# WKV attention, depthwise convolution, top-two expert mixture and GELU bottleneck layers

A Trainium2 kernel in raw Bass, and a series of changes to it. Each change is traced through the code, then its result is given.

The kernel runs a batch of sequences through a software pipeline: `body(g, f, b, a, n)` handles five consecutive sequences at different stages, with unrolled passes before and after a `Fori` loop. Each engine has its own instruction stream, and counting semaphores wrapped in `Signal` order them, where `at(seq, n)` is the n-th increment of a sequence. The printed loops imply `H` = 2, `NT` = 4, `NG` = 4, `EPG` = 2 and `NE` = 8. For the expert mixture the tensor engine fills `pe`, the scalar engine writes the activated groups into the eight slots of `ye`, and the vector engine adds them, weighted by `rw`, into `comb`. The tensor engine then transposes `comb` tile by tile, the scalar engine copies the result into `combt`, and the remaining layers follow.

## The inputs

The reference program's inputs, by name, type and shape:

~~~text
L0_attn_x: float32 [16, 512, 256]
L0_attn_time_decay: float32 [256]
L0_attn_time_first: float32 [256]
L0_attn_time_mix_k: float32 [1, 1, 256]
L0_attn_time_mix_v: float32 [1, 1, 256]
L0_attn_time_mix_r: float32 [1, 1, 256]
L0_attn_Wk: float32 [256, 256]
L0_attn_Wv: float32 [256, 256]
L0_attn_Wr: float32 [256, 256]
L0_attn_Wo: float32 [256, 256]
L0_ffn_dw_kernel: float32 [256, 1, 3]
L0_ffn_dw_bias: float32 [256]
L0_ffn_pw_w: float32 [256, 256]
L0_ffn_pw_b: float32 [256]
L0_ffn_router_w: float32 [8, 256]
L0_ffn_router_b: float32 [8]
L0_ffn_expert_w: float32 [8, 256, 256]
L0_ffn_expert_b: float32 [8, 256]
L0_ffn_out_w: float32 [256, 256]
L0_ffn_out_b: float32 [256]
L0_ffn_norm_w: float32 [256]
L0_ffn_ff_down_w: float32 [64, 256]
L0_ffn_ff_down_b: float32 [64]
L0_ffn_ff_up_w: float32 [256, 64]
L0_ffn_ff_up_b: float32 [256]
~~~

## The kernel

This version passes the check below. Parts that the changes do not touch are left out, as marked.

~~~python
from contextlib import ExitStack
import concourse.bass as bass
from concourse import mybir
F32 = mybir.dt.float32
F16 = mybir.dt.float16
AX_X = mybir.AxisListType.X
ALU = mybir.AluOpType
ACT = mybir.ActivationFunctionType
P = 128
NEG_INF = -1e38
LN_EPS = 1e-5
RMS_EPS = 1e-6
WSCALE = 64.0
VECS = ["time_decay", "time_first", "mix_k", "mix_v", "mix_r", "conv0", "conv1", "conv2", "conv_b", "pw_b"]
class Signal:
    def __init__(self, sem, per):
        self.sem, self.per = sem, per
    def at(self, seq, n=None):
        return self.per * seq + (self.per if n is None else n)
    def rises(self, seq, n):
        value = self.at(seq, n)
        return not isinstance(value, int) or value > 0
def build(nc, x, vecs, w_attn, w_pw, w_router, w_expert, w_out, w_down, w_up, b_rows, b_down, norm_w, out):
    B, T, C = x.shape
    H = C // P
    NT = T // P
    NE = w_router.shape[1]
    HID = w_down.shape[1]
    NG = NE * C // T
    EPG = NE // NG
    RB, UB, OB = NE * C, NE * C + NE, NE * C + NE + C
    NROW = OB + C
    NV = len(VECS)
    with ExitStack() as ctx:
        def sb(name, shape, dt=F32):
            return ctx.enter_context(nc.sbuf_tensor(name, shape, dt))
        def ps(name, shape):
            return ctx.enter_context(nc.psum_tensor(name, shape, F32))
        def sig(name, per):
            return Signal(ctx.enter_context(nc.semaphore(name)), per)
# ... lines 41 to 52 left out
        wul = sb("wul", [HID + 2, C], F16)
        wrout = sb("wrout", [P, H, NE])
        wrh = sb("wrh", [P, H, NE], F16)
        wrl = sb("wrl", [P, H, NE], F16)
        weh = sb("weh", [P, H, NE * C], F16)
        wel = sb("wel", [P, H, NE * C], F16)
        BP = 8
        bias = sb("bias", [BP, NROW // BP])
# ... lines 61 to 67 left out
        ident16 = sb("ident16", [P, P], F16)
        rank = sb("rank", [P, NT, NE])
        minus_half = sb("minus_half", [P, NT])
        sqrt_c = sb("sqrt_c", [P, NT])
# ... lines 72 to 112 left out
        x1l = sb("x1l", [P, H, T], F16)
        lg = sb("lg", [P, NT, NE])
        lg2 = sb("lg2", [P, NT, NE])
        hit = sb("hit", [P, 2, NT, NE])
        top = sb("top", [P, 2, NT])
        first = sb("first", [P, 2, NT])
        gap = sb("gap", [P, NT])
        th = sb("th", [P, NT])
        w12 = sb("w12", [P, 2, NT])
        sel = sb("sel", [P, 2, NT, NE])
        rw = sb("rw", [P, NT, NE])
        NY = 8
        ye = sb("ye", [P, NY, T])
        wstage = ye[:].rearrange("p (h y) t -> p h (y t)", h=H)
        comb = sb("comb", [P, NT, C])
        combt = sb("combt", [P, H, T])
        sq = sb("sq", [P, C])
# ... lines 130 to 178 left out
        wo_done = sig("wo_done", 2)
        xres_in = sig("xres_in", 16)
        x2_ready = sig("x2_ready", 2)
        stats2 = sig("stats2", NT)
        moments2 = sig("moments2", 7)
        rstd2_ready = sig("rstd2_ready", 4)
        xn2_ready = sig("xn2_ready", NT)
        t2_done = sig("t2_done", 2)
        xt2_ready = sig("xt2_ready", 2)
        tap_ready = sig("tap_ready", 2)
        conv = sig("conv", 4)
        pw_done = sig("pw_done", 2)
        s1_ready = sig("s1_ready", 2)
        x1_ready = sig("x1_ready", 2)
        x1h_ready = sig("x1h_ready", 2)
        x1l_ready = sig("x1l_ready", 2)
        routed = sig("routed", 1)
        logits_read = sig("logits_read", 1)
        picks = sig("picks", 11)
        route = sig("route", 5)
        tanh_ready = sig("tanh_ready", 1)
        expert_done = sig("expert_done", NT * NG)
        ye_ready = sig("ye_ready", NT * NG)
        combined = sig("combined", NT * NE)
        t3_done = sig("t3_done", NT)
        combt_ready = sig("combt_ready", NT)
        moe_done = sig("moe_done", 2)
        ms_ready = sig("ms_ready", NT)
        rms_ready = sig("rms_ready", 6)
        h_ready = sig("h_ready", NT)
        xh_ready = sig("xh_ready", 1)
        x2t_ready = sig("x2t_ready", 1)
        t4_done = sig("t4_done", 2)
        ht_ready = sig("ht_ready", 2)
        down_done = sig("down_done", 1)
        ffg_ready = sig("ffg_ready", 1)
        ffh_ready = sig("ffh_ready", 2)
        ffl_ready = sig("ffl_ready", 1)
        up_done = sig("up_done", 2)
        y_ready = sig("y_ready", 2)
        stored = sig("stored", 16)
        x_tok = x.rearrange("b (t p) c -> b p t c", p=P)
        out_tok = out.rearrange("b (t p) c -> b p t c", p=P)
        WKV_AT = {3: 5, 5: 6, 7: 7, 8: 8, 10: 9}
        EARLY_CONST = 5
        BIAS_CONST = 6
        DVE_CONST = BIAS_CONST + 3
        def on(seq):
            return not isinstance(seq, int) or 0 <= seq < B
        def is_first(seq):
            return isinstance(seq, int) and seq == 0
        def dram_seq(ap, seq):
            return ap[bass.ds(seq, 1)].rearrange("a p t c -> p (a t) c")
        def schedule(eng, body, between={}):
            for g in range(-4, 1):
                body(g, g + 1, g + 2, g + 3, g + 4)
                if g in between:
                    between[g]()
            with eng.Fori(1, B - 5) as g:
                body(g, g + 1, g + 2, g + 3, g + 4)
            for g in range(B - 5, B):
                body(g, g + 1, g + 2, g + 3, g + 4)
        block = ctx.enter_context(nc.Block())
        @block.sync
        def _(sp):
            halves = lambda w: w.rearrange("(h p) c -> p h c", p=P)
            sp.dma_start(xa[:], dram_seq(x_tok, 0)).then_inc(x_in.sem, 16)
            sp.dma_start(vec[:], vecs).then_inc(vecs_in.sem, 16)
            for h in range(H):
                sp.dma_start(wstage[:, h], w_expert[h * P:(h + 1) * P, :]).then_inc(stage_in[h].sem, 16)
            sp.dma_start(wa[:], w_attn.rearrange("m (h p) c -> p m h c", p=P)).then_inc(attn_w_in.sem, 16)
            sp.dma_start(wpw[:], halves(w_pw)).then_inc(small_w_in.sem, 16)
            sp.dma_start(wrout[:], halves(w_router)).then_inc(small_w_in.sem, 16)
            sp.dma_start(wout[:], halves(w_out)).then_inc(small_w_in.sem, 16)
            for part in (slice(0, HID), slice(HID, 2 * HID)):
                sp.dma_start(wdown[:, :, part], halves(w_down)).then_inc(small_w_in.sem, 16)
                sp.dma_start(wup[part, :], w_up).then_inc(small_w_in.sem, 16)
# ... lines 256 to 272 left out
            def gather_biases():
                sp.wait_ge(dve_const.sem, BIAS_CONST)
                sp.wait_ge(pool_const.sem, pool_const.per)
                for row, part in ((0, bias_h), (1, bias_l)):
                    for c0, c1 in ((0, OB), (OB, NROW)):
                        sp.dma_start(brow[row:row + 1, c0:c1].rearrange("a (p k) -> a p k", p=BP),
                                     part[:, c0 // BP:c1 // BP]).then_inc(brow_in.sem, 16)
                sp.wait_ge(brow_in.sem, 16 * 4)
                sp.dma_start(wul[HID:HID + 2, :], brow[0:2, UB:UB + C]).then_inc(brow_in.sem, 16)
# ... lines 282 to 284 left out
        def _(pool):
# ... lines 286 to 296 left out
            nc.gpsimd.memset(brow[:], 0.0).then_inc(pool_const.sem, 1)
            for e in range(NE):
                ins = nc.gpsimd.memset(rank[:, :, e:e + 1], float(NE - e))
            ins.then_inc(pool_const.sem, 1)
            pool.wait_ge(pool_const.sem, pool_const.per - 2)
# ... lines 302 to 327 left out
            def inverse_rms(seq, i):
                t = slice(2 * i, 2 * i + 2)
                pool.wait_ge(ms_ready.sem, ms_ready.at(seq, 2 * i + 2))
                if on(seq - 1):
# ... lines 332 to 338 left out
            def body(g, f, b, a, n):
                if on(g):
                    inverse_rms(g, 1)
                if on(n):
                    rstd(n, st1, mo1, pw1, rstd1, shift1, stats1, moments1, rstd1_ready, xn1_ready)
                if on(b):
                    rstd(b, st2, mo2, pw2, rstd2, shift2, stats2, moments2, rstd2_ready, xn2_ready)
                if on(f):
                    inverse_rms(f, 0)
            schedule(pool, body)
        @block.tensor
        def _(te):
            def transpose_all(src, done):
                for h in range(H):
                    for t in range(NT):
                        mm = nc.tensor.transpose(pt[:, h, t * P:(t + 1) * P], src[:, t, h * P:(h + 1) * P], ident[:])
                    mm.then_inc(done.sem, 1)
            def product(dst, weight, m, src, done):
                for h in range(H):
                    mm = nc.tensor.matmul(dst, weight[:, h, m * P:(m + 1) * P], src[:, h, :],
                                          start=h == 0, stop=h == H - 1)
                mm.then_inc(done.sem, 1)
            def body(g, f, b, a, n):
                draining = on(f) and not on(a)
                def experts(t, groups=range(NG)):
                    tok = slice(t * P, (t + 1) * P)
                    for grp in groups:
                        i = t * NG + grp
                        if ye_ready.rises(f, i - 1):
                            te.wait_ge(ye_ready.sem, ye_ready.at(f, i - 1))
                        dst, cols = pe[:, i % 2, :], slice(grp * T, (grp + 1) * T)
                        nc.tensor.matmul(dst, ones2[:], brow[:, cols], start=True, stop=False)
                        for h in range(H):
                            nc.tensor.matmul(dst, x1h[:, h, tok], weh[:, h, cols], start=False, stop=False)
                            nc.tensor.matmul(dst, x1h[:, h, tok], wel[:, h, cols], start=False, stop=False)
                            mm = nc.tensor.matmul(dst, x1l[:, h, tok], weh[:, h, cols], start=False, stop=h == H - 1)
                        mm.then_inc(expert_done.sem, 1)
                def turn_combined(seq, t):
                    te.wait_ge(combined.sem, combined.at(seq, NE * (t + 1)))
                    if t < 2:
                        if on(n):
                            te.wait_ge(xt1_ready.sem, xt1_ready.at(n, t + 1))
                        if on(g):
                            te.wait_ge(ffg_ready.sem, ffg_ready.at(g))
                        if t == 1 and on(b):
                            te.wait_ge(xt2_ready.sem, xt2_ready.at(b, 2))
                    else:
                        te.wait_ge(combt_ready.sem, combt_ready.at(seq, t - 1))
                        if on(seq + 1):
                            te.wait_ge(xt2_ready.sem, xt2_ready.at(seq + 1, t - 1))
                    for h in range(H):
                        mm = nc.tensor.transpose(pt[:, t % 2, h * P:(h + 1) * P], comb[:, t, h * P:(h + 1) * P],
                                                 ident[:])
                    mm.then_inc(t3_done.sem, 1)
                def mix_out(seq, i):
                    if on(seq + 1):
                        te.wait_ge(x2_ready.sem, x2_ready.at(seq + 1, i + 1))
                    if on(seq - 1):
                        te.wait_ge(y_ready.sem, y_ready.at(seq - 1, i + 1))
                    for t in range(2 * i, 2 * i + 2):
                        tok = slice(t * P, (t + 1) * P)
                        te.wait_ge(combt_ready.sem, combt_ready.at(seq, t + 1))
                        dst = po[:, i, t % 2, :]
# ... lines 402 to 409 left out
                def turn_front():
                    te.wait_ge(xn1_ready.sem, xn1_ready.at(n))
                    if on(g):
                        te.wait_ge(ffg_ready.sem, ffg_ready.at(g))
                    if on(a):
                        te.wait_ge(xt1_ready.sem, xt1_ready.at(a))
                    if on(f):
                        te.wait_ge(xt2_ready.sem, xt2_ready.at(f))
                    transpose_all(xn1, t1_done)
# ... lines 419 to 430 left out
                def turn_proj():
                    te.wait_ge(xn2_ready.sem, xn2_ready.at(b))
                    if on(f):
                        te.wait_ge(combt_ready.sem, combt_ready.at(f, 1))
                    if on(n):
                        te.wait_ge(xt1_ready.sem, xt1_ready.at(n))
                    transpose_all(xn2, t2_done)
                def pointwise(half):
                    te.wait_ge(conv.sem, conv.at(f))
                    if on(a):
                        te.wait_ge(tr_ready.sem, tr_ready.at(a, half + 1))
                    else:
                        te.wait_ge(logits_read.sem, logits_read.at(g))
                        if on(b):
                            te.wait_ge(tr_ready.sem, tr_ready.at(b, half + 1))
                    product(pk[:, half, :], wpw, half, cv, pw_done)
# ... lines 447 to 478 left out
                if draining:
                    pointwise(1)
                if on(b) and not on(f):
                    project()
                if on(a):
                    te.wait_ge(mixed.sem, mixed.at(a))
                    for half in range(H):
                        te.wait_ge(v_ready.sem, v_ready.at(a, half + 1))
                        product(pk[:, half, :], wa[:, 2], half, xr, kvr_done)
                if on(f) and not draining:
                    pointwise(0)
                if on(g):
# ... lines 491 to 496 left out
                    transpose_all(hh, t4_done)
                if on(f) and not draining:
                    pointwise(1)
                if on(g):
# ... lines 501 to 504 left out
                    mm.then_inc(down_done.sem, 1)
                if on(b) and on(f):
                    project()
                if on(f):
# ... lines 509 to 516 left out
                    for t in range(NT):
                        tok = slice(t * P, (t + 1) * P)
                        dst = pk[:, 0, t * NE:(t + 1) * NE]
                        nc.tensor.matmul(dst, ones2[:], brow[:, RB:RB + NE], start=True, stop=False)
                        for h in range(H):
                            nc.tensor.matmul(dst, x1h[:, h, tok], wrh[:, h, :], start=False, stop=False)
# ... lines 523 to 544 left out
            def for_attention():
                te.wait_ge(attn_w_in.sem, 16)
            def for_projection():
                te.wait_ge(dve_const.sem, 1)
            def for_pointwise():
                te.wait_ge(small_w_in.sem, small_w_in.per)
# ... lines 551 to 554 left out
        def _(act):
# ... lines 556 to 558 left out
            def body(g, f, b, a, n):
                draining = on(f) and not on(a)
                def fade(m, h):
                    act.wait_ge(xt1_ready.sem, xt1_ready.at(n, h + 1))
                    if on(a):
                        act.wait_ge(kvr_done.sem, kvr_done.at(a, H * (m + 1)))
                    act.activation((xk, xv, xr)[m][:, h, :], xt1[:, h, 0:T], ACT.Identity,
                                   scale=keep[:, m, h:h + 1]).then_inc(faded[m].sem, 1)
                def pointwise_silu(h):
                    act.wait_ge(pw_done.sem, pw_done.at(f, h + 1))
                    if on(g):
                        act.wait_ge(x1l_ready.sem, x1l_ready.at(g))
                    act.activation(x1[:, h, :], pk[:, h, :], ACT.Silu, bias=vec[:, 9, h:h + 1]).then_inc(s1_ready.sem, 1)
                def normalise(seq, src, rs, shift, dst, rstd_ready, ready, turned, tiles):
                    act.wait_ge(rstd_ready.sem, rstd_ready.at(seq))
                    if on(seq - 1):
                        act.wait_ge(turned.sem, turned.at(seq - 1))
                    for t in tiles:
                        act.activation(dst[:, t, :], src[:, t, :], ACT.Identity, scale=rs[:, t:t + 1],
                                       bias=shift[:, t:t + 1]).then_inc(ready.sem, 1)
                def normalise_front(tiles):
                    normalise(n, xa, rstd1, shift1, xn1, rstd1_ready, xn1_ready, t1_done, tiles)
                def normalise_proj(tiles):
                    normalise(b, x2, rstd2, shift2, xn2, rstd2_ready, xn2_ready, t2_done, tiles)
                def silus(t, groups):
                    for grp in groups:
                        i = t * NG + grp
                        act.wait_ge(expert_done.sem, expert_done.at(f, i + 1))
                        if combined.rises(f, EPG * (i + 1 - NY)):
                            act.wait_ge(combined.sem, combined.at(f, EPG * (i + 1 - NY)))
                        act.activation(ye[:, i % NY, :], pe[:, i % 2, :], ACT.Silu,
                                       scale=1.0 / WSCALE).then_inc(ye_ready.sem, 1)
                def copy_combined(seq, t):
                    act.wait_ge(t3_done.sem, t3_done.at(seq, t + 1))
                    if on(seq - 1):
                        act.wait_ge(moe_done.sem, moe_done.at(seq - 1))
                    act.copy(combt[:, :, t * P:(t + 1) * P],
                             pt[:, t % 2, 0:C].rearrange("p (h k) -> p h k", h=H)).then_inc(combt_ready.sem, 1)
                def squares(seq, i):
                    act.wait_ge(moe_done.sem, moe_done.at(seq, i + 1))
                    if on(seq - 1):
                        act.wait_ge(rms_ready.sem, rms_ready.at(seq - 1))
                    for t in range(2 * i, 2 * i + 2):
                        if ms_ready.rises(seq, t):
                            act.wait_ge(ms_ready.sem, ms_ready.at(seq, t))
                        act.activation(sq[:], po[:, i, t % 2, :], ACT.Square,
                                       accum_out=ms[:, t:t + 1]).then_inc(ms_ready.sem, 1)
                def reciprocal():
                    act.wait_ge(wkv.sem, wkv.at(b, 6))
                    act.activation(den[:], den[:], ACT.Ln, bias=one[:, 0:1]).then_inc(ln_ready.sem, 1)
                    act.wait_ge(ln_ready.sem, ln_ready.at(b))
                    act.activation(den[:], den[:], ACT.Exp, scale=-1.0).then_inc(rec_ready.sem, 1)
                def copy_k():
                    for h in range(H):
                        act.wait_ge(kvr_done.sem, kvr_done.at(a, h + 1))
                        if on(b):
                            act.wait_ge(diffs.sem, diffs.at(b))
                        act.copy(kk[:, h, :], pk[:, h, :]).then_inc(k_ready.sem, 1)
                def copy_v():
                    for h in range(H):
                        act.wait_ge(kvr_done.sem, kvr_done.at(a, H + h + 1))
                        if on(b):
                            act.wait_ge(wkv.sem, wkv.at(b))
                        act.copy(vv[:, h, :], pk[:, h, :]).then_inc(v_ready.sem, 1)
                def exponentials():
                    act.wait_ge(diffs.sem, diffs.at(a, 1))
                    for h in range(H):
                        act.activation(fd[:, h, :], fd[:, h, :], ACT.Exp, bias=decay[:, h:h + 1]).then_inc(e1_ready.sem, 1)
                    act.wait_ge(diffs.sem, diffs.at(a, 2))
                    act.activation(gd[:], gd[:], ACT.Exp).then_inc(e2_ready.sem, 1)
                def tanh_r():
                    for h in range(H):
                        act.wait_ge(kvr_done.sem, kvr_done.at(a, 2 * H + h + 1))
                        if on(b):
                            act.wait_ge(wkv.sem, wkv.at(b))
                        act.activation(tr[:, h, :], pk[:, h, :], ACT.Tanh, scale=0.5).then_inc(tr_ready.sem, 1)
                def sigma():
                    act.wait_ge(diffs.sem, diffs.at(a, 3))
                    for h in range(H):
                        act.activation(sd[:, h, :], sd[:, h, :], ACT.Sigmoid, bias=neg_first[:, h:h + 1],
                                       scale=-1.0).then_inc(sg_ready.sem, 1)
                def copy_front():
                    for h in range(H):
                        act.wait_ge(t1_done.sem, t1_done.at(n, h + 1))
                        if on(a):
                            act.wait_ge(mixed.sem, mixed.at(a))
                        act.copy(xt1[:, h, 1:1 + T], pt[:, h, :]).then_inc(xt1_ready.sem, 1)
                def copy_proj():
                    for h in range(H):
                        act.wait_ge(t2_done.sem, t2_done.at(b, h + 1))
                        if on(f):
                            act.wait_ge(x1_ready.sem, x1_ready.at(f, h + 1))
                        act.copy(xt2[:, h, 2:2 + T], pt[:, h, :]).then_inc(xt2_ready.sem, 1)
                def first_tap():
                    for h in range(H):
                        act.wait_ge(xt2_ready.sem, xt2_ready.at(b, h + 1))
                        if on(f):
                            act.wait_ge(pw_done.sem, pw_done.at(f))
                        act.activation(cv[:, h, :], xt2[:, h, 2:2 + T], ACT.Identity, bias=vec[:, 8, h:h + 1],
                                       scale=vec[:, 7, h:h + 1]).then_inc(tap_ready.sem, 1)
                if on(n) and not on(f):
                    if on(a):
                        act.preload_act_table_set("natural_log_exp_and_others")
# ... lines 662 to 679 left out
                    for m in (1, 2):
                        for h in range(H):
                            fade(m, h)
                    return
                if (on(b) or on(a)) and not draining:
                    act.preload_act_table_set("natural_log_exp_and_others")
                if on(a):
                    copy_k()
                if on(g):
                    copy_combined(g, 2)
                if on(b) and not draining:
                    reciprocal()
                if draining:
# ... lines 693 to 715 left out
                if on(a):
                    sigma()
                if on(f) and not draining:
                    act.preload_act_table_set("silu_and_others")
                if on(f):
# ... lines 721 to 730 left out
                    act.wait_ge(down_done.sem, down_done.at(g))
                    if on(g - 1):
                        act.wait_ge(ffl_ready.sem, ffl_ready.at(g - 1))
                        act.wait_ge(up_done.sem, up_done.at(g - 1))
                    act.activation(ffg[:], pt[:, 0, :], ACT.Gelu, bias=bdown[:, 0:1]).then_inc(ffg_ready.sem, 1)
                    act.wait_ge(ffg_ready.sem, ffg_ready.at(g))
                    act.copy(ffs[:], ffg[:]).then_inc(ffh_ready.sem, 1)
                    act.copy(ffh[0:HID, :], ffg[0:HID, :]).then_inc(ffh_ready.sem, 1)
                if on(f):
                    act.wait_ge(x2_ready.sem, x2_ready.at(f))
                    if on(g):
                        act.wait_ge(xh_ready.sem, xh_ready.at(g))
                    act.copy(x2t[:], x2[:]).then_inc(x2t_ready.sem, 1)
                    act.preload_act_table_set("silu_and_others")
                    silus(0, (0, 1))
                    act.wait_ge(route.sem, route.at(f, 1))
                    if on(g):
                        act.wait_ge(route.sem, route.at(g))
                    act.activation(th[:], gap[:], ACT.Tanh, scale=0.5 / WSCALE).then_inc(tanh_ready.sem, 1)
                    for i in range(2, 6):
                        silus(i // NG, (i % NG,))
                        if on(n):
                            normalise_front((i - 2,))
                    silus(1, (2,))
                if on(n):
                    copy_front()
                if on(f):
                    silus(1, (3,))
                    if on(n):
                        fade(0, 0)
                    copy_combined(f, 0)
                    silus(2, (0,))
                    if on(n):
                        fade(0, 1)
                    for i in range(1, NG + 1):
                        silus(2 + i // NG, (i % NG,))
                        if on(b):
                            normalise_proj((i - 1,))
                    silus(3, (1,))
                if on(b):
                    copy_proj()
                if on(f):
                    if on(n):
                        fade(2, 0)
                    silus(3, (2,))
                    copy_combined(f, 1)
                if on(b):
                    first_tap()
                if on(f):
                    if on(n):
                        fade(1, 0)
                        fade(1, 1)
                        fade(2, 1)
                    silus(3, (3,))
                    squares(f, 0)
            def for_feed_forward():
                act.wait_ge(small_w_in.sem, small_w_in.per)
            schedule(act, body, {-2: for_feed_forward})
        @block.vector
        def _(dve):
            v = nc.vector
            dve.wait_ge(vecs_in.sem, 16)
# ... lines 793 to 824 left out
            def expert_parts():
                for h in range(H):
                    dve.wait_ge(stage_in[h].sem, stage_in[h].per)
                    v.tensor_scalar(weh[:, h, :], wstage[:, h], WSCALE, None, ALU.mult).then_inc(weh_ready.sem, 1)
                    dve.wait_ge(weh_ready.sem, h + 1)
                    v.scalar_tensor_tensor(out=wel[:, h, :], in0=wstage[:, h], scalar=WSCALE, in1=weh[:, h, :],
                                           op0=ALU.mult, op1=ALU.subtract).then_inc(wel_ready.sem, 1)
            def body(g, f, b, a, n):
                def wkv_step(i):
                    if i == 0:
                        dve.wait_ge(e2_ready.sem, e2_ready.at(a))
                        dve.wait_ge(v_ready.sem, v_ready.at(a))
                        v.tensor_tensor(ev[:], gd[:], vv[:], ALU.mult).then_inc(wkv.sem, 1)
                    elif i in (1, 2):
                        h = i - 1
                        dve.wait_ge(e1_ready.sem, e1_ready.at(a, h + 1))
                        dve.wait_ge(wkv.sem, wkv.at(a, 1))
                        v.tensor_tensor_scan(aa[:, h, 1:1 + T], fd[:, h, :], ev[:, h, :], 0.0, ALU.mult,
                                             ALU.add).then_inc(wkv.sem, 1)
                    elif i in (3, 4):
                        h = i - 3
                        v.tensor_tensor_scan(bb[:, h, 1:1 + T], fd[:, h, :], gd[:, h, :], 0.0, ALU.mult,
                                             ALU.add).then_inc(wkv.sem, 1)
                    elif i == 5:
                        dve.wait_ge(sg_ready.sem, sg_ready.at(a))
                        dve.wait_ge(wkv.sem, wkv.at(a, 5))
                        if on(b):
                            dve.wait_ge(rwkv_ready.sem, rwkv_ready.at(b))
                        v.scalar_tensor_tensor(out=den[:], in0=bb[:, :, 0:T], scalar=1.0, in1=sd[:],
                                               op0=ALU.subtract, op1=ALU.mult).then_inc(wkv.sem, 1)
                    elif i == 6:
                        v.tensor_tensor(num[:], aa[:, :, 0:T], vv[:], ALU.subtract).then_inc(wkv.sem, 1)
                    elif i == 7:
                        dve.wait_ge(wkv.sem, wkv.at(a, 7))
                        v.tensor_tensor(num[:], num[:], sd[:], ALU.mult).then_inc(wkv.sem, 1)
                    elif i == 8:
                        dve.wait_ge(wkv.sem, wkv.at(a, 8))
                        v.tensor_tensor(num[:], num[:], vv[:], ALU.add).then_inc(wkv.sem, 1)
                    elif i == 9:
                        dve.wait_ge(wkv.sem, wkv.at(a, 9))
                        dve.wait_ge(tr_ready.sem, tr_ready.at(a))
                        v.scalar_tensor_tensor(out=num[:], in0=tr[:], scalar=1.0, in1=num[:], op0=ALU.add,
                                               op1=ALU.mult).then_inc(wkv.sem, 1)
                def residual(i):
                    dve.wait_ge(xres_in.sem, xres_in.at(b))
                    if on(f):
                        dve.wait_ge(xn2_ready.sem, xn2_ready.at(f))
                        dve.wait_ge(x2t_ready.sem, x2t_ready.at(f))
                    dve.wait_ge(wo_done.sem, wo_done.at(b, i + 1))
                    t = slice(2 * i, 2 * i + 2)
                    v.tensor_tensor(x2[:, t, :], po[:, i], xres[:, t, :], ALU.add).then_inc(x2_ready.sem, 1)
                def stats_proj():
                    dve.wait_ge(x2_ready.sem, x2_ready.at(b))
                    if on(f):
                        dve.wait_ge(rstd2_ready.sem, rstd2_ready.at(f))
                    for t in range(NT):
                        v.bn_stats(st2[:, t, :], x2[:, t, :]).then_inc(stats2.sem, 1)
                def convolve(seq):
                    for tap in (1, 2):
                        for h in range(H):
                            dve.wait_ge(tap_ready.sem, tap_ready.at(seq, h + 1))
                            if tap == 2:
                                dve.wait_ge(conv.sem, conv.at(seq, h + 1))
                            v.scalar_tensor_tensor(out=cv[:, h, :], in0=xt2[:, h, 2 - tap:2 - tap + T],
                                                   scalar=vec[:, 7 - tap, h:h + 1], in1=cv[:, h, :],
                                                   op0=ALU.mult, op1=ALU.add).then_inc(conv.sem, 1)
                def mix(seq, m, dst):
                    for h in range(H):
                        dve.wait_ge(faded[m].sem, faded[m].at(seq, h + 1))
                        v.scalar_tensor_tensor(out=dst[:, h, :], in0=xt1[:, h, 1:1 + T], scalar=vec[:, 2 + m, h:h + 1],
                                               in1=dst[:, h, :], op0=ALU.mult, op1=ALU.add).then_inc(mixed.sem, 1)
                def last_sum():
# ... lines 897 to 899 left out
                    for i in range(2):
                        dve.wait_ge(up_done.sem, up_done.at(g, i + 1))
                        t = slice(2 * i, 2 * i + 2)
                        v.scalar_tensor_tensor(out=yo[:, t, :], in0=po[:, i], scalar=1.0 / WSCALE, in1=xh[:, t, :],
                                               op0=ALU.mult, op1=ALU.add).then_inc(y_ready.sem, 1)
                def stats_front():
                    dve.wait_ge(x_in.sem, x_in.at(n))
                    if on(a):
                        dve.wait_ge(rstd1_ready.sem, rstd1_ready.at(a))
                    for t in range(NT):
                        v.bn_stats(st1[:, t, :], xa[:, t, :]).then_inc(stats1.sem, 1)
                def quotient():
                    dve.wait_ge(rec_ready.sem, rec_ready.at(b))
                    dve.wait_ge(wkv.sem, wkv.at(b))
                    if on(f):
                        dve.wait_ge(wo_done.sem, wo_done.at(f))
                    v.tensor_tensor(rwkv[:], num[:], den[:], ALU.mult).then_inc(rwkv_ready.sem, 1)
                def scale_h(i):
                    dve.wait_ge(rms_ready.sem, rms_ready.at(g, 3 * i + 3))
                    if on(g - 1):
                        dve.wait_ge(t4_done.sem, t4_done.at(g - 1))
                        dve.wait_ge(xh_ready.sem, xh_ready.at(g - 1))
                    for t in range(2 * i, 2 * i + 2):
                        v.scalar_tensor_tensor(out=hh[:, t, :], in0=po[:, i, t % 2, :], scalar=rms[:, t:t + 1],
                                               in1=normw[:], op0=ALU.mult, op1=ALU.mult).then_inc(h_ready.sem, 1)
                def running_maximum():
                    if on(b):
                        dve.wait_ge(diffs.sem, diffs.at(b))
                    for h in range(H):
                        dve.wait_ge(k_ready.sem, k_ready.at(a, h + 1))
                        v.tensor_tensor_scan(pp[:, h, 1:1 + T], decay[:, h:h + 1].to_broadcast([P, T]), kk[:, h, :],
                                             NEG_INF, ALU.add, ALU.max).then_inc(p_ready.sem, 1)
                def differences():
                    dve.wait_ge(p_ready.sem, p_ready.at(a))
                    if on(b):
                        dve.wait_ge(wkv.sem, wkv.at(b))
                    v.tensor_tensor(fd[:], pp[:, :, 0:T], pp[:, :, 1:1 + T], ALU.subtract).then_inc(diffs.sem, 1)
                    v.tensor_tensor(gd[:], kk[:], pp[:, :, 1:1 + T], ALU.subtract).then_inc(diffs.sem, 1)
                def difference_sd():
                    v.tensor_tensor(sd[:], kk[:], pp[:, :, 0:T], ALU.subtract).then_inc(diffs.sem, 1)
                if on(n) and not on(f):
                    if on(b):
                        quotient()
# ... lines 943 to 961 left out
                    mix(n, 1, xv)
                    return
                if on(a):
                    running_maximum()
                    differences()
                    mix(a, 2, xr)
                if on(g):
                    scale_h(0)
                if on(f) and on(a) and not is_first(f):
                    convolve(f)
                if on(g):
# ... lines 973 to 998 left out
                if on(f):
                    wide = lambda x: x.unsqueeze(2).to_broadcast([P, NT, NE])
                    def largest(j, src):
                        v.tensor_reduce(top[:, j], src[:], AX_X, ALU.max).then_inc(picks.sem, 1)
                    def ranked(j, src):
                        dve.wait_ge(picks.sem, picks.at(f, 6 * j + 1))
                        v.tensor_tensor(hit[:, j], src[:], wide(top[:, j]), ALU.is_equal).then_inc(picks.sem, 1)
                        dve.wait_ge(picks.sem, picks.at(f, 6 * j + 2))
                        v.tensor_tensor(hit[:, j], hit[:, j], rank[:], ALU.mult).then_inc(picks.sem, 1)
                    def first_of(j):
                        dve.wait_ge(picks.sem, picks.at(f, 6 * j + 3))
                        v.tensor_reduce(first[:, j], hit[:, j], AX_X, ALU.max).then_inc(picks.sem, 1)
                    def select(j):
                        dve.wait_ge(picks.sem, picks.at(f, 6 * j + 4))
                        v.tensor_tensor(sel[:, j], rank[:], wide(first[:, j]), ALU.is_equal).then_inc(picks.sem, 1)
                    dve.wait_ge(routed.sem, routed.at(f))
                    if on(g):
                        dve.wait_ge(route.sem, route.at(g))
                    v.tensor_copy(lg[:], pk[:, 0, 0:NT * NE].rearrange("p (t e) -> p t e", e=NE)).then_inc(logits_read.sem, 1)
                if on(a):
                    wkv_step(2)
# ... lines 1020 to 1032 left out
                    residual(0)
                if on(f):
                    select(0)
                if on(b):
                    residual(1)
                if on(f):
                    dve.wait_ge(picks.sem, picks.at(f, 5))
                    v.scalar_tensor_tensor(out=lg2[:], in0=sel[:, 0], scalar=NEG_INF, in1=lg[:], op0=ALU.mult,
                                           op1=ALU.add).then_inc(picks.sem, 1)
                if on(a):
                    wkv_step(4)
                if on(f):
                    dve.wait_ge(picks.sem, picks.at(f, 6))
                    largest(1, lg2)
                    dve.wait_ge(picks.sem, picks.at(f, 7))
                    v.tensor_tensor(gap[:], top[:, 0], top[:, 1], ALU.subtract).then_inc(route.sem, 1)
                    ranked(1, lg2)
                    first_of(1)
                    select(1)
                if on(f):
                    dve.wait_ge(tanh_ready.sem, tanh_ready.at(f))
                    if on(g):
                        dve.wait_ge(combined.sem, combined.at(g))
                    for j, s in ((0, 0.5), (1, -0.5)):
                        v.tensor_scalar(w12[:, j, :], th[:], s, 0.5, ALU.mult, ALU.add).then_inc(route.sem, 1)
                    dve.wait_ge(picks.sem, picks.at(f))
                    dve.wait_ge(route.sem, route.at(f, 3))
                    v.tensor_tensor(sel[:], sel[:], w12[:].unsqueeze(3).to_broadcast([P, 2, NT, NE]),
                                    ALU.mult).then_inc(route.sem, 1)
                    dve.wait_ge(route.sem, route.at(f, 4))
                    v.tensor_tensor(rw[:], sel[:, 0], sel[:, 1], ALU.add).then_inc(route.sem, 1)
                    dve.wait_ge(route.sem, route.at(f, 5))
                    for t in range(NT):
                        for grp in range(NG):
                            i = t * NG + grp
                            dve.wait_ge(ye_ready.sem, ye_ready.at(f, i + 1))
                            for k in range(EPG):
                                e = grp * EPG + k
                                src = ye[:, i % NY, k * C:(k + 1) * C]
                                if e == 0:
                                    if on(g):
                                        dve.wait_ge(t3_done.sem, t3_done.at(g, t + 1))
                                    v.tensor_scalar(comb[:, t, :], src, rw[:, t, 0:1], None,
                                                    ALU.mult).then_inc(combined.sem, 1)
                                else:
                                    dve.wait_ge(combined.sem, combined.at(f, t * NE + e))
                                    v.scalar_tensor_tensor(out=comb[:, t, :], in0=src, scalar=rw[:, t, e:e + 1],
                                                           in1=comb[:, t, :], op0=ALU.mult,
                                                           op1=ALU.add).then_inc(combined.sem, 1)
                            if on(a) and i in WKV_AT:
                                wkv_step(WKV_AT[i])
                            if on(b) and i == 1:
                                stats_proj()
                            if on(b) and not on(n) and i == 14:
                                convolve(b)
                            if on(g) and i == 4:
                                last_sum()
                            if on(n) and i == 12:
                                mix(n, 0, xk)
                            if on(n) and i == 14:
                                mix(n, 1, xv)
                else:
                    last_sum()
            schedule(dve, body, {-4: constants})
def kernel(**inputs):
    import numpy as np
    import concourse.bacc as bacc
    from concourse.bass_utils import run_bass_kernel_spmd
    g = {k: np.asarray(v) for k, v in inputs.items()}
    C = g["L0_attn_x"].shape[2]
# ... lines 1103 to 1123 left out
    args = [nc.dram_tensor(k, v.shape, mybir.dt.from_np(v.dtype), kind="ExternalInput").ap() for k, v in arrays.items()]
    shape = g["L0_attn_x"].shape
    out = nc.dram_tensor("out_y", shape, F32, kind="ExternalOutput").ap()
    build(nc, *args, out)
    r = run_bass_kernel_spmd(nc, [arrays], core_ids=[0])
    return r.results[0]["out_y"]
~~~

## The check

Each version is built for the chip and then run in the instruction-level simulator with its race detector on. The run must end, and the outputs must be finite and agree with the reference within bounds. A version can fail by a data race (a PSUM bank conflict among them), a semaphore race, a deadlock, NaN or inf, wrong values, a read of memory that it has not written, or a refusal by the build. The simulator fills memory that was never written with NaN and refuses most reads of bytes that still belong to an earlier tile.

## Change 1, to the kernel above

~~~diff
--- before.py
+++ after.py
@@ -199,7 +199,8 @@
         tanh_ready = sig("tanh_ready", 1)
         expert_done = sig("expert_done", NT * NG)
         ye_ready = sig("ye_ready", NT * NG)
-        combined = sig("combined", NT * NE)
+        combined = sig("combined", NT * (NE - 1) + 1)
+        comb_begun = sig("comb_begun", NT - 1)
         t3_done = sig("t3_done", NT)
         combt_ready = sig("combt_ready", NT)
         moe_done = sig("moe_done", 2)
@@ -223,6 +224,8 @@
         EARLY_CONST = 5
         BIAS_CONST = 6
         DVE_CONST = BIAS_CONST + 3
+        def sums(t, n):
+            return t * (NE - 1) + n + 1
         def on(seq):
             return not isinstance(seq, int) or 0 <= seq < B
         def is_first(seq):
@@ -374,7 +377,7 @@
                             mm = nc.tensor.matmul(dst, x1l[:, h, tok], weh[:, h, cols], start=False, stop=h == H - 1)
                         mm.then_inc(expert_done.sem, 1)
                 def turn_combined(seq, t):
-                    te.wait_ge(combined.sem, combined.at(seq, NE * (t + 1)))
+                    te.wait_ge(combined.sem, combined.at(seq, sums(t, NE - 1)))
                     if t < 2:
                         if on(n):
                             te.wait_ge(xt1_ready.sem, xt1_ready.at(n, t + 1))
@@ -584,10 +587,20 @@
                     for grp in groups:
                         i = t * NG + grp
                         act.wait_ge(expert_done.sem, expert_done.at(f, i + 1))
-                        if combined.rises(f, EPG * (i + 1 - NY)):
-                            act.wait_ge(combined.sem, combined.at(f, EPG * (i + 1 - NY)))
+                        if i >= NY:
+                            old_t, old_grp = (i - NY) // NG, (i - NY) % NG
+                            act.wait_ge(combined.sem, combined.at(f, sums(old_t, EPG * old_grp + EPG - 1)))
+                        elif on(g):
+                            act.wait_ge(combined.sem, combined.at(g))
                         act.activation(ye[:, i % NY, :], pe[:, i % 2, :], ACT.Silu,
                                        scale=1.0 / WSCALE).then_inc(ye_ready.sem, 1)
+                def begin_combined(t):
+                    act.wait_ge(route.sem, route.at(f))
+                    act.wait_ge(ye_ready.sem, ye_ready.at(f, t * NG + 1))
+                    if on(g):
+                        act.wait_ge(t3_done.sem, t3_done.at(g, t + 1))
+                    act.activation(comb[:, t, :], ye[:, t * NG % NY, 0:C], ACT.Identity,
+                                   scale=rw[:, t, 0:1]).then_inc(comb_begun.sem, 1)
                 def copy_combined(seq, t):
                     act.wait_ge(t3_done.sem, t3_done.at(seq, t + 1))
                     if on(seq - 1):
@@ -751,6 +764,7 @@
                         silus(i // NG, (i % NG,))
                         if on(n):
                             normalise_front((i - 2,))
+                    begin_combined(1)
                     silus(1, (2,))
                 if on(n):
                     copy_front()
@@ -764,8 +778,11 @@
                         fade(0, 1)
                     for i in range(1, NG + 1):
                         silus(2 + i // NG, (i % NG,))
+                        if i == 1:
+                            begin_combined(2)
                         if on(b):
                             normalise_proj((i - 1,))
+                    begin_combined(3)
                     silus(3, (1,))
                 if on(b):
                     copy_proj()
@@ -1053,6 +1070,7 @@
                     dve.wait_ge(tanh_ready.sem, tanh_ready.at(f))
                     if on(g):
                         dve.wait_ge(combined.sem, combined.at(g))
+                        dve.wait_ge(comb_begun.sem, comb_begun.at(g))
                     for j, s in ((0, 0.5), (1, -0.5)):
                         v.tensor_scalar(w12[:, j, :], th[:], s, 0.5, ALU.mult, ALU.add).then_inc(route.sem, 1)
                     dve.wait_ge(picks.sem, picks.at(f))
@@ -1069,13 +1087,16 @@
                             for k in range(EPG):
                                 e = grp * EPG + k
                                 src = ye[:, i % NY, k * C:(k + 1) * C]
-                                if e == 0:
+                                if e == 0 and t > 0:
+                                    dve.wait_ge(comb_begun.sem, comb_begun.at(f, t))
+                                elif e == 0:
                                     if on(g):
                                         dve.wait_ge(t3_done.sem, t3_done.at(g, t + 1))
                                     v.tensor_scalar(comb[:, t, :], src, rw[:, t, 0:1], None,
                                                     ALU.mult).then_inc(combined.sem, 1)
                                 else:
-                                    dve.wait_ge(combined.sem, combined.at(f, t * NE + e))
+                                    if t == 0 or e > 1:
+                                        dve.wait_ge(combined.sem, combined.at(f, sums(t, e - 1)))
                                     v.scalar_tensor_tensor(out=comb[:, t, :], in0=src, scalar=rw[:, t, e:e + 1],
                                                            in1=comb[:, t, :], op0=ALU.mult,
                                                            op1=ALU.add).then_inc(combined.sem, 1)
~~~

The first expert's weighted term of `comb` for token tiles 1 to 3 moves to the scalar engine in `begin_combined`, counted by `comb_begun`, and `combined` is renumbered through `sums`. Two things are to be checked: whether every wait on `combined` names the count its sum reaches, and whether each `ye` slot and `rw` stay unchanged until `begin_combined` has read them.

With `NE` = 8, `sums(t, n)` gives 7t + n + 1. In tile 0 the vector engine adds to `combined` for `e` from 0 to 7, so sum `e` makes e + 1. Each later tile adds only for `e` from 1 to 7, so sum `e` makes 7t + e + 1. `turn_combined` waits for 8, 15, 22 and 29, the last sum of each tile. The vector engine waits for sum `e - 1`, or for `comb_begun` where that term is the scalar engine's. From silu 8 on, `silus` waits for 2, 4, 6 and 8 and then 9, 11, 13 and 15, the last sum of the group whose slot it rewrites. Every wait names its sum.

`begin_combined` reads `ye` slots 4, 0 and 4, each after its `ye_ready` count. Silu 12 rewrites slot 4 after `sums(1, 1)` = 9, and that sum follows `comb_begun` 1, which the activation raises on completion (the Trainium skill, "PSUM — Partial Sum Buffer"). The next sequence's first eight silus wait for `combined.at(g)`, which lies behind all three counts. `rw` is written with the fifth `route` count, which `begin_combined` awaits, and its rewrite waits for `comb_begun.at(g)`. Both stay unchanged until read.

Verdict: it passes the check.

Result: the version passed the check.

## Change 2, on top of change 1

~~~diff
--- before.py
+++ after.py
@@ -1070,7 +1070,6 @@
                     dve.wait_ge(tanh_ready.sem, tanh_ready.at(f))
                     if on(g):
                         dve.wait_ge(combined.sem, combined.at(g))
-                        dve.wait_ge(comb_begun.sem, comb_begun.at(g))
                     for j, s in ((0, 0.5), (1, -0.5)):
                         v.tensor_scalar(w12[:, j, :], th[:], s, 0.5, ALU.mult, ALU.add).then_inc(route.sem, 1)
                     dve.wait_ge(picks.sem, picks.at(f))
~~~

The vector engine no longer waits for the previous sequence's `comb_begun` count before it computes new routing weights, and keeps only the wait on `combined`. Two things are to be checked: whether every read of `rw` by `begin_combined` is ordered before `rw` is rewritten, and whether `combined` can reach `combined.at(g)` only after `comb_begun` has reached `comb_begun.at(g)`.

`begin_combined` reads `rw[:, t, 0:1]` for tiles 1 to 3, and each activation carries one `comb_begun` increment. The rewrite of `rw` is the fifth `route` instruction of the next sequence, behind `dve.wait_ge(combined.sem, combined.at(g))`. The vector engine's own reads of `rw` are the sums that raise `combined`, so that wait covers them. The scalar engine's reads are covered provided that this count implies all three activations.

`combined.at(g)` is 29(g + 1), reached by the last sum of tile 3 of sequence g. Before the sums of tiles 1, 2 and 3 of that sequence, the vector engine passes waits for 3g + 1, 3g + 2 and 3g + 3 on `comb_begun`. The last of these equals `comb_begun.at(g)`, so `combined` cannot reach 29(g + 1) first. An increment attached to an engine instruction fires on its completion (the Trainium skill, "PSUM — Partial Sum Buffer"), so the three reads of `rw` are finished. The removed line asked for a count that the same engine had already awaited.

Verdict: it passes the check.

Result: the version passed the check.

## Change 3, on top of change 2

~~~diff
--- before.py
+++ after.py
@@ -225,7 +225,7 @@
         BIAS_CONST = 6
         DVE_CONST = BIAS_CONST + 3
         def sums(t, n):
-            return t * (NE - 1) + n + 1
+            return t * (NE - 1) + n + (1 if t == 0 and n > 0 else 0) + (1 if t > 0 else 0)
         def on(seq):
             return not isinstance(seq, int) or 0 <= seq < B
         def is_first(seq):
@@ -1094,8 +1094,7 @@
                                     v.tensor_scalar(comb[:, t, :], src, rw[:, t, 0:1], None,
                                                     ALU.mult).then_inc(combined.sem, 1)
                                 else:
-                                    if t == 0 or e > 1:
-                                        dve.wait_ge(combined.sem, combined.at(f, sums(t, e - 1)))
+                                    dve.wait_ge(combined.sem, combined.at(f, t * NE + e))
                                     v.scalar_tensor_tensor(out=comb[:, t, :], in0=src, scalar=rw[:, t, e:e + 1],
                                                            in1=comb[:, t, :], op0=ALU.mult,
                                                            op1=ALU.add).then_inc(combined.sem, 1)
~~~

`sums` is rewritten with conditional terms, and the vector engine's wait before each accumulation into `comb` becomes an unconditional wait for `t * NE + e` on `combined`. Two things are to be checked: whether `sums` still yields the counts that `turn_combined` and `silus` need, and whether `combined` reaches `t * NE + e` through increments issued before that wait.

The new `sums` gives n + 1 for tile 0 when `n > 0`, 0 for tile 0 when `n` is 0, and 7t + n + 1 for later tiles. `turn_combined` passes `NE - 1` = 7 and gets 8, 15, 22 and 29. `silus` passes `EPG * old_grp + EPG - 1`, which is 1, 3, 5 or 7, and gets 2, 4, 6, 8 for tile 0 and 9, 11, 13, 15 for tile 1. Only `sums(0, 0)` has a new value, and neither caller asks for it. This place holds.

`combined` is raised by the vector engine's own sums, while `begin_combined` raises `comb_begun`. In tile 0 of sequence 0 the wait before sum `e` asks for `e` counts, and the sums 0 to e - 1 have given them. After tile 0 the count is 8. Tile 1 adds nothing for `e == 0`, since that branch only waits for `comb_begun`. At `e == 1` the new wait asks for 1 * 8 + 1 = 9. The ninth increment belongs to the `scalar_tensor_tensor` behind this very wait, so the vector engine blocks on itself and the program deadlocks.

Verdict: it deadlocks.

Result: the version deadlocked.

~~~text
DeadlockException: Deadlock detected!
simulate(): machine quiescent with 13 timeline(s) still parked — deadlock:
  Core 0: DVE waits for an instruction of its own.
  The program has branches, so an instruction said to be still to come may never run.
  Core 0: DVE is stuck at I-4825 (TensorScalarPtr, kernel.py:1098): combined (Sem160) is 8 and must be >= 9. DVE I-4825 (TensorScalarPtr, kernel.py:1098) would add 1, but DVE is stuck at it; 194 more instructions would add to it.
  Core 0: PL is stuck at I-306 (TensorTensor, kernel.py:337): ms_ready (Sem165) is 0 and must be >= 2. ACT I-3258 (Activation, kernel.py:617) would add 1, but comes 28 instructions after I-3215, where ACT is stuck; 27 more instructions would add to it.
  C
~~~
